# A change to a kernel

A Trainium2 kernel in raw Bass. Each change is traced through the code before it is run; then its result is given, and at the end why.

## The inputs

The reference program's inputs, by name, type and shape:

~~~text
x: float32 [4, 64, 256, 256]
L0_conv_z: float32 [1, 256, 33]
L0_conv_Xw1: float32 [33, 64]
L0_conv_Xb1: float32 [64]
L0_conv_Xw2: float32 [64, 64]
L0_conv_Xb2: float32 [64]
L0_conv_Xw3: float32 [64, 64]
L0_conv_Xb3: float32 [64]
L0_conv_Xwo: float32 [64, 64]
L0_conv_Xfreq: float32 [1, 64]
L0_conv_Yw1: float32 [33, 64]
L0_conv_Yb1: float32 [64]
L0_conv_Yw2: float32 [64, 64]
L0_conv_Yb2: float32 [64]
L0_conv_Yw3: float32 [64, 64]
L0_conv_Yb3: float32 [64]
L0_conv_Ywo: float32 [64, 64]
L0_conv_Yfreq: float32 [1, 64]
L0_conv_bias: float32 [64]
~~~

## The kernel

This version passes the check below.

~~~python
import math
from contextlib import ExitStack
import numpy as np
import concourse.bass as bass
from concourse import mybir
F32 = mybir.dt.float32
F32R = mybir.dt.float32r
ALU = mybir.AluOpType
ACT = mybir.ActivationFunctionType
P = 128
H = P
TWO_PI = 2.0 * math.pi
ROUND = 1.5 * 2.0 ** 23
PI_INSIDE = 3.1415925
LAYERS = 3
STEPS = 3
WARM_START = 5
WARM_LAYER = (2, 3, 3)
WARM_END = 18
KINDS = "TTTT"
TURN = len(KINDS)
PAIRS = 2 * TURN
def decay_table(seq, channels, fft_size):
    t = np.linspace(0.0, 1.0, seq).astype(np.float32)
    deltas = np.linspace(math.log(0.01) / 1.5, math.log(0.01) / 0.3, channels).astype(np.float32)
    decay = np.exp(-(t[None, :] * np.abs(deltas)[:, None])).astype(np.float32)
    return np.concatenate([decay, decay / np.float32(fft_size)], axis=0)
def backwards(ap):
    step, count = ap.ap[-1]
    return bass.AP(ap.tensor, ap.offset + step * (count - 1), [*ap.ap[:-1], [-step, count]])
def build_program(nc, x, xt, networks, bias, decay, out, E, ORDER, S):
    C = x.shape[0]
    assert S == 2 * H and 2 * C == P and 2 * ORDER == P and C % TURN == 0
    ITERS = C // TURN
    GROW = S + P
    TURNED = [c for c in range(TURN) if KINDS[c] == "T"]
    grev = nc.dram_tensor("filters_reversed", (P, GROW), F32, kind="Internal").ap()
    with ExitStack() as ctx:
        def sb(name, shape, dt=F32):
            return ctx.enter_context(nc.sbuf_tensor(name, shape, dt))
        def sem(name):
            return ctx.enter_context(nc.semaphore(name))
        nets = sb("nets", [P, 2, networks.shape[2]])
        zt = [nets[:, f, 0:H] for f in range(2)]
        weights = [[nets[:, f, H + l * ORDER:H + (l + 1) * ORDER] for l in range(LAYERS + 1)] for f in range(2)]
        cols = [nets[:, f, H + (LAYERS + 1) * ORDER:] for f in range(2)]
        rate = sb("rate", [P, 2])
        decay_sb = sb("decay_sb", [P, 2, H])
        bias_bc = sb("bias_bc", [P, C])
        turns = sb("turns", [P, 2, H])
        whole = sb("whole", [P, 2, H])
        rest = sb("rest", [P, 2, H])
        reduced = sb("reduced", [P, 2, H])
        hidden = sb("hidden", [P, 2, H])
        grow = sb("grow", [P, 2, H])
        idle = sb("idle", [P, 2 * S], mybir.dt.bfloat16)
        x_raw = sb("x_raw", [P, PAIRS, 2, 2, S])
        x_side = sb("x_side", [P, 2 * len(TURNED), 2, 2, S])
        y_out = sb("y_out", [P, PAIRS, 2, 2, S])
        x_hi = sb("x_hi", [P, 2, 2, S], F32R)
        x_lo = sb("x_lo", [P, 2, 2, S], F32R)
        z_hi = sb("z_hi", [P, 2, 2, 2, S], F32R)
        z_lo = sb("z_lo", [P, 2, 2, 2, S], F32R)
        z_raw = sb("z_raw", [P, 2, 2, S])
        t_stage = sb("t_stage", [P, TURN, 2, S])
        t_hi = sb("t_hi", [P, TURN, 2, S], F32R)
        t_lo = sb("t_lo", [P, TURN, 2, S], F32R)
        t_raw = sb("t_raw", [P, TURN, 2, H])
        psz = ctx.enter_context(nc.psum_tensor("psz", [P, 2, 2, 2, S], F32))
        psy = ctx.enter_context(nc.psum_tensor("psy", [P, 2, 2, 2, S], F32))
        idle_ready = sem("idle_ready")
        nets_landed = [sem(f"nets_landed{f}") for f in range(2)]
        rate_ready = sem("rate_ready")
        bias_landed = sem("bias_landed")
        tables_landed = sem("tables_landed")
        mlp_product = [sem(f"mlp_product{f}") for f in range(2)]
        mlp_step = [sem(f"mlp_step{f}") for f in range(2)]
        mlp_reduced = [sem(f"mlp_reduced{f}") for f in range(2)]
        mlp_sine = [sem(f"mlp_sine{f}") for f in range(2)]
        rows_ready = [sem(f"rows_ready{f}") for f in range(2)]
        rows_stored = [sem(f"rows_stored{f}") for f in range(2)]
        zeros_stored = sem("zeros_stored")
        x_landed = [sem(f"x_landed{q}") for q in range(PAIRS)]
        side_landed = [sem(f"side_landed{q}") for q in range(2 * len(TURNED))]
        t_landed = [sem(f"t_landed{c}") for c in range(TURN)]
        t_first_landed = sem("t_first_landed")
        y_stored = [sem(f"y_stored{q}") for q in range(PAIRS)]
        first_hi = sem("first_hi")
        first_raw = sem("first_raw")
        first_split = sem("first_split")
        t_hi_done = sem("t_hi_done")
        t_raw_done = sem("t_raw_done")
        t_split = sem("t_split")
        x_hi_done = sem("x_hi_done")
        x_split = sem("x_split")
        z_product = sem("z_product")
        z_hi_done = sem("z_hi_done")
        z_lo_done = sem("z_lo_done")
        y_product = sem("y_product")
        y_done = sem("y_done")
        halves = [slice(0, ORDER), slice(ORDER, P)]
        def layer_product(l, f):
            return psz[:, l % 2, f, 0, 0:H]
        def side_slot(q):
            return 2 * TURNED.index(q // 2) + q % 2
        block = ctx.enter_context(nc.Block())
        @block.sync
        def _(sp):
            def load_x(i, q):
                channel = TURN * i + q // 2
                src = x[bass.ds(channel, 1), q % 2, :, :].rearrange("o p e -> p (o e)")
                sp.dma_start(x_raw[:, q, :, :, :].rearrange("p a k j -> p (a k j)"), src).then_inc(x_landed[q], 16)
            def load_side(i, q):
                slot = side_slot(q)
                src = xt[bass.ds(len(TURNED) * i + slot // 2, 1), q % 2, :, :].rearrange("o p e -> p (o e)")
                dst = x_side[:, slot, :, :, :].rearrange("p h a r -> p (h a r)")
                sp.dma_start(dst, src).then_inc(side_landed[slot], 16)
            def store_y(i, q):
                channel = TURN * i + q // 2
                dst = out[bass.ds(channel, 1), q % 2, :, :].rearrange("o p e -> p (o e)")
                sp.dma_start(dst, y_out[:, q, :, :, :].rearrange("p a k j -> p (a k j)")).then_inc(y_stored[q], 16)
            def load_t(i, c):
                src = bass.AP(grev.tensor, (TURN * i + c) * GROW, [[1, P], [C * GROW, 2], [1, S]])
                sp.dma_start(t_stage[:, c, :, :], src).then_inc(t_landed[c], 16)
            def store_rows(f):
                for g, part in enumerate(halves):
                    dst = bass.AP(grev.tensor, f * C * GROW + g * H, [[GROW, C], [1, H]])
                    sp.dma_start(dst, grow[part, f, :]).then_inc(rows_stored[f], 16)
            for f in range(2):
                sp.dma_start(nets[:, f, :], networks[f, :, :]).then_inc(nets_landed[f], 16)
            sp.dma_start(decay_sb[:, :, :].rearrange("p f k -> p (f k)"), decay).then_inc(tables_landed, 16)
            sp.wait_ge(idle_ready, 1)
            dst = bass.AP(grev.tensor, S, [[GROW, P], [1, P]])
            sp.dma_start(dst, idle[:, 0:2 * P].bitcast(F32)).then_inc(zeros_stored, 16)
            sp.dma_start(bias_bc[:, :], bias.partition_broadcast(P)).then_inc(bias_landed, 16)
            for q in range(3):
                load_x(0, q)
            load_side(0, 0)
            sp.wait_ge(rows_ready[0], 1)
            store_rows(0)
            sp.wait_ge(rows_ready[1], 1)
            store_rows(1)
            sp.wait_ge(zeros_stored, 16)
            sp.wait_ge(rows_stored[0], 32)
            first = bass.AP(grev.tensor, 0, [[1, P], [1, S]])
            sp.dma_start(t_stage[:, 0, 0, :], first).then_inc(t_first_landed, 16)
            sp.wait_ge(rows_stored[1], 32)
            second = bass.AP(grev.tensor, C * GROW, [[1, P], [1, S]])
            sp.dma_start(t_stage[:, 0, 1, :], second).then_inc(t_landed[0], 16)
            load_t(0, 1)
            load_x(0, 3)
            load_side(0, 1)
            load_x(0, 4)
            load_t(0, 2)
            load_side(0, 2)
            load_x(0, 5)
            load_side(0, 3)
            load_t(0, 3)
            load_x(0, 6)
            load_side(0, 4)
            load_x(0, 7)
            for q in range(5, PAIRS):
                load_side(0, q)
            def iteration(i, last):
                for q in range(PAIRS):
                    if q % 2 == 0 and not last:
                        sp.wait_ge(t_split, TURN * i + q // 2 + 1)
                        sp.wait_ge(t_raw_done, TURN * i + q // 2 + 1)
                        load_t(i + 1, q // 2)
                    sp.wait_ge(y_done, 2 * PAIRS * i + 2 * q + 2)
                    store_y(i, q)
                    if not last:
                        load_x(i + 1, q)
                        if q // 2 in TURNED:
                            load_side(i + 1, q)
            with sp.Fori(0, ITERS - 1) as i:
                iteration(i, False)
            iteration(ITERS - 1, True)
            for q in range(PAIRS):
                sp.wait_ge(y_stored[q], 16 * (ITERS + 1))
        @block.tensor
        def _(pe):
            def warm_up(count):
                for _ in range(count):
                    pe.matmul(psy[:, 0, 0, :, :], idle[:, 0:P], idle[:, :], start=True, stop=True)
            pe.wait_ge(idle_ready, 1)
            warm_up(WARM_START)
            for l in range(LAYERS + 1):
                for f in range(2):
                    if l:
                        pe.wait_ge(mlp_sine[f], l)
                    else:
                        pe.wait_ge(nets_landed[f], 16)
                    for rows in halves:
                        k = slice(rows.start, rows.start + E) if l == 0 else rows
                        src = zt[f][k, :] if l == 0 else hidden[k, f, :]
                        mm = pe.matmul(layer_product(l, f)[rows, :], weights[f][l][k, :], src,
                                       start=True, stop=True)
                    mm.then_inc(mlp_product[f], 1)
                    if l < LAYERS:
                        warm_up(WARM_LAYER[l])
            warm_up(WARM_END)
            def product(ps, hi, lo, raw, c, f):
                pe.matmul(ps, hi, t_hi[:, c, f, :], start=True, stop=False)
                pe.matmul(ps, hi, t_lo[:, c, f, :], start=False, stop=False)
                pe.matmul(ps, lo, t_hi[:, c, f, :], start=False, stop=False)
                return pe.matmul(ps[:, 0:H], raw, t_raw[:, c, f, :], start=False, stop=True)
            def first_unit():
                ps, j = psz[:, 0, 0, 0, :], slice(0, P)
                pe.wait_ge(first_hi, 1)
                pe.matmul(ps, x_hi[:, 0, 0, j], t_hi[:, 0, 0, :], start=True, stop=False)
                pe.matmul(ps, x_lo[:, 0, 0, j], t_hi[:, 0, 0, :], start=False, stop=False)
                pe.wait_ge(first_raw, 1)
                pe.matmul(ps[:, 0:H], x_raw[:, 0, 0, 1, j], t_raw[:, 0, 0, :], start=False, stop=False)
                pe.wait_ge(first_split, 1)
                pe.matmul(ps, x_hi[:, 0, 0, j], t_lo[:, 0, 0, :], start=False, stop=True)
            def stage1(i, pair, first=False):
                q = pair % PAIRS
                s, c = q % 2, q // 2
                pe.wait_ge(x_split, PAIRS * i + pair + 1)
                if first:
                    first_unit()
                elif q % 2 == 0:
                    pe.wait_ge(t_split, TURN * i + pair // 2 + 1)
                    pe.wait_ge(t_raw_done, TURN * i + pair // 2 + 1)
                for a in range(2):
                    for jc in range(1 if first and a == 0 else 0, 2):
                        j = slice(jc * P, jc * P + P)
                        mm = product(psz[:, s, a, jc, :], x_hi[:, s, a, j], x_lo[:, s, a, j],
                                     x_raw[:, q, a, 1, j], c, 0)
                    mm.then_inc(z_product, 1)
            def stage2_data(i, q):
                s, c = q % 2, q // 2
                for a in range(2):
                    pe.wait_ge(z_lo_done, 2 * PAIRS * i + 2 * q + a + 1)
                    for ic in range(2):
                        r = slice(ic * P, ic * P + P)
                        mm = product(psy[:, s, a, ic, :], z_hi[:, s, 0, a, r], z_lo[:, s, 0, a, r],
                                     z_raw[:, s, a, r], c, 1)
                    mm.then_inc(y_product, 1)
            def stage2_filter(i, q):
                s, c = q % 2, q // 2
                far, near = slice(0, H), slice(H, S)
                pe.wait_ge(z_lo_done, 2 * PAIRS * i + 2 * q + 2)
                def terms(ps, taps, k, start, stop):
                    hi, lo = t_hi[:, c, 1, taps], t_lo[:, c, 1, taps]
                    pe.matmul(ps, hi, z_hi[:, s, k, :, :], start=start, stop=False)
                    pe.matmul(ps, lo, z_hi[:, s, k, :, :], start=False, stop=False)
                    return pe.matmul(ps, hi, z_lo[:, s, k, :, :], start=False, stop=stop)
                terms(psy[:, s, 0, :, :], near, 0, True, True).then_inc(y_product, 1)
                terms(psy[:, s, 1, :, :], far, 0, True, False)
                terms(psy[:, s, 1, :, :], near, 1, False, True).then_inc(y_product, 1)
            stage1(0, 0, first=True)
            pe.wait_ge(t_split, 1)
            pe.wait_ge(t_raw_done, 1)
            def iteration(i, last):
                for q in range(PAIRS):
                    if not last or q + 1 < PAIRS:
                        stage1(i, q + 1)
                    if KINDS[q // 2] == "D":
                        stage2_data(i, q)
                    else:
                        stage2_filter(i, q)
            with pe.Fori(0, ITERS - 1) as i:
                iteration(i, False)
            iteration(ITERS - 1, True)
        @block.scalar
        def _(act):
            for l in range(LAYERS):
                for f in range(2):
                    act.wait_ge(mlp_reduced[f], l + 1)
                    nc.scalar.activation(hidden[:, f, :], reduced[:, f, :], ACT.Sin,
                                         scale=2.0 * PI_INSIDE).then_inc(mlp_sine[f], 1)
            def split_t(i, c):
                act.wait_ge(t_landed[c % TURN], 16 * (i + c // TURN + 1))
                k = c % TURN
                nc.scalar.copy(t_hi[:, k, :, :], t_stage[:, k, :, :]).then_inc(t_hi_done, 1)
                nc.scalar.copy(t_raw[:, k, :, :], t_stage[:, k, :, H:S]).then_inc(t_raw_done, 1)
            def split_x(i, pair):
                q = pair % PAIRS
                act.wait_ge(x_landed[q], 16 * (i + pair // PAIRS + 1))
                nc.scalar.copy(x_hi[:, q % 2, :, :], x_raw[:, q, :, 0, :]).then_inc(x_hi_done, 1)
            def evacuate(i, pair):
                q = pair % PAIRS
                s = q % 2
                for a in range(2):
                    act.wait_ge(z_product, 2 * PAIRS * i + 2 * pair + a + 1)
                    if KINDS[q // 2] == "D":
                        nc.scalar.copy(z_raw[:, s, a, :], backwards(psz[:, s, a, 1, :]))
                        nc.scalar.copy(z_hi[:, s, 0, a, :], backwards(psz[:, s, a, 0, :])).then_inc(z_hi_done, 1)
                    else:
                        nc.scalar.copy(z_hi[:, s, :, a, :], psz[:, s, a, :, :]).then_inc(z_hi_done, 1)
            split_x(0, 0)
            split_x(0, 1)
            act.wait_ge(t_first_landed, 16)
            nc.scalar.copy(t_hi[:, 0, 0, :], t_stage[:, 0, 0, :]).then_inc(first_hi, 1)
            nc.scalar.copy(t_raw[:, 0, 0, :], t_stage[:, 0, 0, H:S]).then_inc(first_raw, 1)
            act.wait_ge(t_landed[0], 16)
            nc.scalar.copy(t_hi[:, 0, 1, :], t_stage[:, 0, 1, :]).then_inc(t_hi_done, 1)
            nc.scalar.copy(t_raw[:, 0, 1, :], t_stage[:, 0, 1, H:S]).then_inc(t_raw_done, 1)
            evacuate(0, 0)
            def iteration(i, last):
                for q in range(PAIRS):
                    if q % 2 == 0 and not (last and q // 2 + 1 >= TURN):
                        split_t(i, q // 2 + 1)
                    if not last or q + 2 < PAIRS:
                        split_x(i, q + 2)
                    if not last or q + 1 < PAIRS:
                        evacuate(i, q + 1)
            with act.Fori(0, ITERS - 1) as i:
                iteration(i, False)
            iteration(ITERS - 1, True)
        @block.vector
        def _(dve):
            nc.vector.memset(idle[:, :], 0.0).then_inc(idle_ready, 1)
            for q in range(PAIRS):
                dve.sem_inc(y_stored[q], 16)
            for f in range(2):
                dve.wait_ge(nets_landed[f], 16)
                nc.vector.tensor_scalar(rate[:, f:f + 1], cols[f][:, LAYERS:LAYERS + 1], 1.0 / TWO_PI, None,
                                        ALU.mult).then_inc(rate_ready, 1)
            for l in range(LAYERS):
                for f in range(2):
                    if l == 0:
                        dve.wait_ge(rate_ready, f + 1)
                    dve.wait_ge(mlp_product[f], l + 1)
                    nc.vector.tensor_scalar(turns[:, f, :], layer_product(l, f), cols[f][:, l:l + 1],
                                            rate[:, f:f + 1], ALU.add, ALU.mult).then_inc(mlp_step[f], 1)
                    dve.wait_ge(mlp_step[f], STEPS * l + 1)
                    nc.vector.tensor_scalar(whole[:, f, :], turns[:, f, :], ROUND, ROUND,
                                            ALU.add, ALU.subtract).then_inc(mlp_step[f], 1)
                    dve.wait_ge(mlp_step[f], STEPS * l + 2)
                    nc.vector.tensor_tensor(rest[:, f, :], turns[:, f, :], whole[:, f, :],
                                            ALU.subtract).then_inc(mlp_step[f], 1)
                    dve.wait_ge(mlp_step[f], STEPS * l + 3)
                    nc.vector.tensor_scalar(reduced[:, f, :], rest[:, f, :], 0.5, -0.5,
                                            ALU.min, ALU.max).then_inc(mlp_reduced[f], 1)
            dve.wait_ge(tables_landed, 16)
            for f in range(2):
                dve.wait_ge(mlp_product[f], LAYERS + 1)
                nc.vector.tensor_tensor(backwards(grow[:, f, :]), layer_product(LAYERS, f), decay_sb[:, f, :],
                                        ALU.mult).then_inc(rows_ready[f], 1)
            dve.wait_ge(bias_landed, 16)
            def split_t(i, c):
                dve.wait_ge(t_hi_done, TURN * i + c + 1)
                k = c % TURN
                nc.vector.tensor_tensor(t_lo[:, k, :, :], t_stage[:, k, :, :],
                                        t_hi[:, k, :, :].bitcast(F32), ALU.subtract).then_inc(t_split, 1)
            def split_x(i, pair):
                q = pair % PAIRS
                dve.wait_ge(x_hi_done, PAIRS * i + pair + 1)
                nc.vector.tensor_tensor(x_lo[:, q % 2, :, :], x_raw[:, q, :, 0, :],
                                        x_hi[:, q % 2, :, :].bitcast(F32), ALU.subtract).then_inc(x_split, 1)
            def split_z(i, pair):
                q = pair % PAIRS
                s = q % 2
                for a in range(2):
                    dve.wait_ge(z_hi_done, 2 * PAIRS * i + 2 * pair + a + 1)
                    if KINDS[q // 2] == "D":
                        nc.vector.tensor_tensor(z_lo[:, s, 0, a, :], backwards(psz[:, s, a, 0, :]),
                                                z_hi[:, s, 0, a, :].bitcast(F32),
                                                ALU.subtract).then_inc(z_lo_done, 1)
                    else:
                        nc.vector.tensor_tensor(z_lo[:, s, :, a, :], psz[:, s, a, :, :],
                                                z_hi[:, s, :, a, :].bitcast(F32),
                                                ALU.subtract).then_inc(z_lo_done, 1)
            def finish_y(i, q):
                s = q % 2
                scale = bias_bc[:, bass.ds(TURN * i + q // 2, 1)]
                dve.wait_ge(y_stored[q], 16 * (i + 1))
                if KINDS[q // 2] == "T":
                    dve.wait_ge(side_landed[side_slot(q)], 16 * (i + 1))
                for a in range(2):
                    dve.wait_ge(y_product, 2 * PAIRS * i + 2 * q + a + 1)
                    if KINDS[q // 2] == "D":
                        nc.vector.scalar_tensor_tensor(out=y_out[:, q, a, :, :], in0=x_raw[:, q, a, :, :],
                                                       scalar=scale, in1=backwards(psy[:, s, a, :, :]),
                                                       op0=ALU.mult, op1=ALU.add).then_inc(y_done, 1)
                    else:
                        nc.vector.scalar_tensor_tensor(out=y_out[:, q, a, :, :],
                                                       in0=x_side[:, side_slot(q), a, :, :],
                                                       scalar=scale, in1=psy[:, s, a, :, :],
                                                       op0=ALU.mult, op1=ALU.add).then_inc(y_done, 1)
            split_x(0, 0)
            split_x(0, 1)
            dve.wait_ge(first_hi, 1)
            nc.vector.tensor_tensor(t_lo[:, 0, 0, :], t_stage[:, 0, 0, :], t_hi[:, 0, 0, :].bitcast(F32),
                                    ALU.subtract).then_inc(first_split, 1)
            dve.wait_ge(t_hi_done, 1)
            nc.vector.tensor_tensor(t_lo[:, 0, 1, :], t_stage[:, 0, 1, :], t_hi[:, 0, 1, :].bitcast(F32),
                                    ALU.subtract).then_inc(t_split, 1)
            split_z(0, 0)
            def iteration(i, last):
                for q in range(PAIRS):
                    if q % 2 == 0 and not (last and q // 2 + 1 >= TURN):
                        split_t(i, q // 2 + 1)
                    if not last or q + 2 < PAIRS:
                        split_x(i, q + 2)
                    if not last or q + 1 < PAIRS:
                        split_z(i, q + 1)
                    finish_y(i, q)
            with dve.Fori(0, ITERS - 1) as i:
                iteration(i, False)
            iteration(ITERS - 1, True)
def kernel(**inputs):
    import concourse.bacc as _bacc
    from concourse.bass_utils import run_bass_kernel_spmd as _run
    nc = _bacc.Bacc("TRN2", target_bir_lowering=False, num_devices=1)
    arrays = {}
    def given(name, a):
        a = np.ascontiguousarray(a)
        arrays[name] = a
        return nc.dram_tensor(name, a.shape, mybir.dt.from_np(a.dtype), kind="ExternalInput").ap()
    x = np.asarray(inputs["x"])
    images, channels, seq, _ = x.shape
    turned = np.array([c for c in range(channels) if KINDS[c % TURN] == "T"])
    straight = np.array([c for c in range(channels) if KINDS[c % TURN] == "D"], int)
    x_pairs = x.reshape(2, 2, channels, 2, P, seq).transpose(2, 0, 4, 1, 3, 5)
    x_turned = x.reshape(2, 2, channels, seq, 2, P)[:, :, turned, ::-1, :, ::-1].transpose(2, 0, 5, 4, 1, 3)
    z_t = np.asarray(inputs["L0_conv_z"])[0].T
    embedding, order = z_t.shape[0], inputs["L0_conv_Xw2"].shape[0]
    networks = np.zeros((2, 2, order, H + (LAYERS + 1) * order + LAYERS + 1), np.float32)
    for n, f in enumerate("XY"):
        networks[n, 0, 0:embedding, 0:H] = z_t[:, H:]
        networks[n, 1, 0:embedding, 0:H] = z_t[:, :H]
        at = H
        for name in ("w1", "w2", "w3", "wo", "b1", "b2", "b3", "freq"):
            a = np.asarray(inputs[f"L0_conv_{f}{name}"])
            a = a if name[0] == "w" else a.reshape(-1, 1)
            networks[n, :, 0:a.shape[0], at:at + a.shape[1]] = a
            at += a.shape[1]
    decay = decay_table(seq, channels, 2 * seq).reshape(2, channels, 2, H)[:, :, ::-1].transpose(2, 1, 0, 3)
    args = [
        given("x_dram", x_pairs.reshape(channels, 2, P, 4 * seq)),
        given("x_turned_dram", x_turned.reshape(len(turned), 2, P, 4 * seq)),
        given("networks", networks.reshape(2, P, -1)),
        given("bias_dram", inputs["L0_conv_bias"]),
        given("decay", decay.reshape(P, seq)),
    ]
    out = nc.dram_tensor("out_dram", (channels, 2, P, 4 * seq), mybir.dt.from_np(x.dtype), kind="ExternalOutput").ap()
    build_program(nc, *args, out, embedding, order, seq)
    r = _run(nc, [arrays], core_ids=[0])
    y = np.asarray(r.results[0]["out_dram"])
    result = np.empty((2, 2, channels, seq, seq), y.dtype)
    d = y[straight].reshape(len(straight), 2, P, 2, 2, seq)
    result[:, :, straight] = d.transpose(1, 3, 0, 4, 2, 5).reshape(2, 2, len(straight), seq, seq)
    t = y[turned].reshape(len(turned), 2, P, 2, 2, seq)[:, :, ::-1, :, :, ::-1]
    result[:, :, turned] = t.transpose(1, 4, 0, 5, 3, 2).reshape(2, 2, len(turned), seq, seq)
    return result.reshape(images, channels, seq, seq)
~~~

## The check

Each version is built for the chip and then run in the instruction-level simulator with its race detector on. The run must end, and the outputs must be finite and agree with the reference within bounds. A version can fail by a data race, a semaphore race, a deadlock, NaN or inf, wrong values, a read of memory that it has not written, or a refusal by the build. The simulator fills memory that was never written with NaN and refuses most reads of bytes that still belong to an earlier tile.

## Change 1, to the kernel above

~~~diff
--- before.py
+++ after.py
@@ -14,7 +14,7 @@
 PI_INSIDE = 3.1415925
 LAYERS = 3
 STEPS = 3
-WARM_START = 5
+WARM_START = 4
 WARM_LAYER = (2, 3, 3)
 WARM_END = 18
 KINDS = "TTTT"
@@ -45,14 +45,14 @@
         weights = [[nets[:, f, H + l * ORDER:H + (l + 1) * ORDER] for l in range(LAYERS + 1)] for f in range(2)]
         cols = [nets[:, f, H + (LAYERS + 1) * ORDER:] for f in range(2)]
         rate = sb("rate", [P, 2])
-        decay_sb = sb("decay_sb", [P, 2, H])
+        decay_sb = sb("decay_sb", [C, 2, 2, H])
         bias_bc = sb("bias_bc", [P, C])
         turns = sb("turns", [P, 2, H])
         whole = sb("whole", [P, 2, H])
         rest = sb("rest", [P, 2, H])
         reduced = sb("reduced", [P, 2, H])
         hidden = sb("hidden", [P, 2, H])
-        grow = sb("grow", [P, 2, H])
+        grow = sb("grow", [C, 2, GROW])
         idle = sb("idle", [P, 2 * S], mybir.dt.bfloat16)
         x_raw = sb("x_raw", [P, PAIRS, 2, 2, S])
         x_side = sb("x_side", [P, 2 * len(TURNED), 2, 2, S])
@@ -79,7 +79,6 @@
         mlp_sine = [sem(f"mlp_sine{f}") for f in range(2)]
         rows_ready = [sem(f"rows_ready{f}") for f in range(2)]
         rows_stored = [sem(f"rows_stored{f}") for f in range(2)]
-        zeros_stored = sem("zeros_stored")
         x_landed = [sem(f"x_landed{q}") for q in range(PAIRS)]
         side_landed = [sem(f"side_landed{q}") for q in range(2 * len(TURNED))]
         t_landed = [sem(f"t_landed{c}") for c in range(TURN)]
@@ -101,6 +100,8 @@
         halves = [slice(0, ORDER), slice(ORDER, P)]
         def layer_product(l, f):
             return psz[:, l % 2, f, 0, 0:H]
+        def row_products(f):
+            return psz[0:C, :, f, 0, 0:H]
         def side_slot(q):
             return 2 * TURNED.index(q // 2) + q % 2
         block = ctx.enter_context(nc.Block())
@@ -123,35 +124,21 @@
                 src = bass.AP(grev.tensor, (TURN * i + c) * GROW, [[1, P], [C * GROW, 2], [1, S]])
                 sp.dma_start(t_stage[:, c, :, :], src).then_inc(t_landed[c], 16)
             def store_rows(f):
-                for g, part in enumerate(halves):
-                    dst = bass.AP(grev.tensor, f * C * GROW + g * H, [[GROW, C], [1, H]])
-                    sp.dma_start(dst, grow[part, f, :]).then_inc(rows_stored[f], 16)
+                sp.wait_ge(rows_ready[f], 2)
+                sp.dma_start(grev[f * C:f * C + C, :], grow[:, f, :]).then_inc(rows_stored[f], 16)
             for f in range(2):
                 sp.dma_start(nets[:, f, :], networks[f, :, :]).then_inc(nets_landed[f], 16)
-            sp.dma_start(decay_sb[:, :, :].rearrange("p f k -> p (f k)"), decay).then_inc(tables_landed, 16)
-            sp.wait_ge(idle_ready, 1)
-            dst = bass.AP(grev.tensor, S, [[GROW, P], [1, P]])
-            sp.dma_start(dst, idle[:, 0:2 * P].bitcast(F32)).then_inc(zeros_stored, 16)
+            sp.dma_start(decay_sb[:, :, :, :].rearrange("c f g k -> c (f g k)"), decay).then_inc(tables_landed, 16)
             sp.dma_start(bias_bc[:, :], bias.partition_broadcast(P)).then_inc(bias_landed, 16)
             for q in range(3):
                 load_x(0, q)
             load_side(0, 0)
-            sp.wait_ge(rows_ready[0], 1)
-            store_rows(0)
-            sp.wait_ge(rows_ready[1], 1)
-            store_rows(1)
-            sp.wait_ge(zeros_stored, 16)
-            sp.wait_ge(rows_stored[0], 32)
-            first = bass.AP(grev.tensor, 0, [[1, P], [1, S]])
-            sp.dma_start(t_stage[:, 0, 0, :], first).then_inc(t_first_landed, 16)
-            sp.wait_ge(rows_stored[1], 32)
-            second = bass.AP(grev.tensor, C * GROW, [[1, P], [1, S]])
-            sp.dma_start(t_stage[:, 0, 1, :], second).then_inc(t_landed[0], 16)
-            load_t(0, 1)
             load_x(0, 3)
             load_side(0, 1)
+            store_rows(0)
+            store_rows(1)
+            sp.wait_ge(t_first_landed, 16)
             load_x(0, 4)
-            load_t(0, 2)
             load_side(0, 2)
             load_x(0, 5)
             load_side(0, 3)
@@ -191,11 +178,11 @@
                         pe.wait_ge(mlp_sine[f], l)
                     else:
                         pe.wait_ge(nets_landed[f], 16)
-                    for rows in halves:
+                    for g, rows in enumerate(halves):
                         k = slice(rows.start, rows.start + E) if l == 0 else rows
                         src = zt[f][k, :] if l == 0 else hidden[k, f, :]
-                        mm = pe.matmul(layer_product(l, f)[rows, :], weights[f][l][k, :], src,
-                                       start=True, stop=True)
+                        to = row_products(f)[:, g, :] if l == LAYERS else layer_product(l, f)[rows, :]
+                        mm = pe.matmul(to, weights[f][l][k, :], src, start=True, stop=True)
                     mm.then_inc(mlp_product[f], 1)
                     if l < LAYERS:
                         warm_up(WARM_LAYER[l])
@@ -292,6 +279,15 @@
                         nc.scalar.copy(z_hi[:, s, :, a, :], psz[:, s, a, :, :]).then_inc(z_hi_done, 1)
             split_x(0, 0)
             split_x(0, 1)
+            act.wait_ge(rows_stored[0], 16)
+            first = bass.AP(grev.tensor, 0, [[1, P], [1, S]])
+            act.dma_start(t_stage[:, 0, 0, :], first).then_inc(t_first_landed, 16)
+            act.wait_ge(rows_stored[1], 16)
+            second = bass.AP(grev.tensor, C * GROW, [[1, P], [1, S]])
+            act.dma_start(t_stage[:, 0, 1, :], second).then_inc(t_landed[0], 16)
+            for c in range(1, 3):
+                src = bass.AP(grev.tensor, c * GROW, [[1, P], [C * GROW, 2], [1, S]])
+                act.dma_start(t_stage[:, c, :, :], src).then_inc(t_landed[c], 16)
             act.wait_ge(t_first_landed, 16)
             nc.scalar.copy(t_hi[:, 0, 0, :], t_stage[:, 0, 0, :]).then_inc(first_hi, 1)
             nc.scalar.copy(t_raw[:, 0, 0, :], t_stage[:, 0, 0, H:S]).then_inc(first_raw, 1)
@@ -313,6 +309,8 @@
         @block.vector
         def _(dve):
             nc.vector.memset(idle[:, :], 0.0).then_inc(idle_ready, 1)
+            for f in range(2):
+                nc.vector.memset(grow[:, f, S:GROW], 0.0).then_inc(rows_ready[f], 1)
             for q in range(PAIRS):
                 dve.sem_inc(y_stored[q], 16)
             for f in range(2):
@@ -338,7 +336,8 @@
             dve.wait_ge(tables_landed, 16)
             for f in range(2):
                 dve.wait_ge(mlp_product[f], LAYERS + 1)
-                nc.vector.tensor_tensor(backwards(grow[:, f, :]), layer_product(LAYERS, f), decay_sb[:, f, :],
+                row = backwards(grow[:, f, 0:S].rearrange("c (g k) -> c g k", g=2))
+                nc.vector.tensor_tensor(row, row_products(f), decay_sb[:, f, :, :],
                                         ALU.mult).then_inc(rows_ready[f], 1)
             dve.wait_ge(bias_landed, 16)
             def split_t(i, c):
@@ -429,13 +428,13 @@
             a = a if name[0] == "w" else a.reshape(-1, 1)
             networks[n, :, 0:a.shape[0], at:at + a.shape[1]] = a
             at += a.shape[1]
-    decay = decay_table(seq, channels, 2 * seq).reshape(2, channels, 2, H)[:, :, ::-1].transpose(2, 1, 0, 3)
+    decay = decay_table(seq, channels, 2 * seq).reshape(2, channels, 2, H)[:, :, ::-1].transpose(1, 0, 2, 3)
     args = [
         given("x_dram", x_pairs.reshape(channels, 2, P, 4 * seq)),
         given("x_turned_dram", x_turned.reshape(len(turned), 2, P, 4 * seq)),
         given("networks", networks.reshape(2, P, -1)),
         given("bias_dram", inputs["L0_conv_bias"]),
-        given("decay", decay.reshape(P, seq)),
+        given("decay", decay.reshape(channels, 2 * seq)),
     ]
     out = nc.dram_tensor("out_dram", (channels, 2, P, 4 * seq), mybir.dt.from_np(x.dtype), kind="ExternalOutput").ap()
     build_program(nc, *args, out, embedding, order, seq)
~~~

### Trace

1. Hunks, in order.
 - `WARM_START` goes from 5 to 4: dummy matmuls into psy.
 - `decay_sb` becomes [C, 2, 2, H] and `grow` becomes [C, 2, GROW].
 - `zeros_stored` is removed.
 - `row_products(f)` is added as psz[0:C, :, f, 0, 0:H].
 - `store_rows` becomes one DMA per f, behind `rows_ready[f]` at 2.
 - SP loses the zero store, its waits on `zeros_stored` and `rows_stored`, both first t loads, `load_t(0, 1)` and `load_t(0, 2)`. It gains a wait on `t_first_landed`.
 - The last layer's matmuls write `row_products(f)[:, g, :]`.
 - ACT gains waits on `rows_stored` at 16 and four DMAs.
 - DVE gains two memsets of the tail of grow, and its decay multiply is reshaped.
 - The host decay layout changes to (c, f, g, k).

2. Sizes: P=128, S=256, H=128, C=64, ORDER=64, GROW=384, TURN=4, ITERS=16. SBUF change per partition: `decay_sb` goes from 1024 to 2048 bytes and `grow` from 1024 to 3072. That is 3 KiB more. Buffers by bytes: nets is 2·(128+256+4)·4 = 3104. rate 8, bias_bc 256, turns through hidden 5·1024 = 5120, idle 1024. x_raw, x_side and y_out are 32768 each, 98304 together. x_hi and x_lo 8192, z_hi and z_lo 16384, z_raw 4096. t_stage, t_hi and t_lo 24576, t_raw 4096. With decay_sb and grow 5120, the sum is 170280 bytes, well below about 208 KiB.

3. The last layer's PSUM banks. Each psz[:, s, a] is 2·256·4 = 2048 bytes, one bank, numbered 2s+a. For f=0, g=0 writes bank 0 and g=1 writes bank 2; for f=1 they write banks 1 and 3. The g=1 matmul reads SBUF partitions 64 to 127 and writes partitions 0 to 63, so the two halves are different row tiles with the same column tile. The Trainium skill's PSUM page says that different row tiles must not write one bank at once. Here they have separate banks, so the question closes. Output is [64, 128], and the weight slice has 64 columns, which fits.

4. Are earlier readers of those banks finished? Layer 2 of f used bank f. Its DVE read precedes `mlp_step`, `mlp_reduced` and `mlp_sine[f]` at 3, which PE awaits through `pe.wait_ge(mlp_sine[f], l)`. Layer 1 used bank 2+f and was finished a layer before. Closed.

5. Can stage 1 overwrite bank 1 before DVE reads `row_products(1)`? `stage1(0, 0, first=True)` writes banks 0 and 1 after `pe.wait_ge(first_hi, 1)`. ACT's `first_hi` copy comes after `act.wait_ge(rows_stored[1], 16)`, which needs SP's store, which needs `rows_ready[1]` at 2, which the DVE multiply provides. The chain covers all four banks.

6. Operands of the multiply. Output row is grow[:, f, 0:256] viewed as [64, 2, 128], with the last dim reversed: element (g, k) lands at g·128 + 127 − k. The old store put the same value at `g * H`. Decay was (g, c, f, k) and is now (c, f, g, k) with the same reversal of g. One input is in PSUM and one in SBUF, both starting at partition 0, all F32. Values agree.

7. Tail of grow. The memsets write columns 256 to 383 and increment `rows_ready[f]` to 1. The multiply brings it to 2, and SP waits for 2. One engine produces both increments, and SP needs both. The store copies all 384 columns, so removing the zero DMA leaves no unwritten DRAM. `idle_ready` still has its PE reader.

8. Deadlock. SP issues its loads, then waits `rows_ready[0]` and `rows_ready[1]` at 2. DVE reaches these from nets, sine and tables, none behind SP's later work. SP then waits `t_first_landed`, which ACT issues after `x_landed[0]`, `x_landed[1]` and `rows_stored[0]`; those loads were already issued. ACT's wait on `rows_stored[1]` needs only SP's second store, issued before SP's wait. No cycle.

9. Who orders each read of grev against its writes? Writes are two SP DMAs: rows 0 to 63 (`rows_stored[0]`) and rows 64 to 127 (`rows_stored[1]`).
 - ACT `first` reads from row 0 after `rows_stored[0]` at 16. Fine.
 - ACT `second` and the loads for c=1 and 2 read after both waits. Fine.
 - SP's `load_t(0, 3)` survives unchanged after `load_side(0, 3)`. Its source starts at 3·GROW with a dim [C·GROW, 2], so it reads rows 3 and 67. SP's waits before it are `rows_ready[0]`, `rows_ready[1]`, and `sp.wait_ge(t_first_landed, 16)`.

10. Does `t_first_landed` imply the second store? ACT issues the DMA that increments it after `act.wait_ge(rows_stored[0], 16)` but before `act.wait_ge(rows_stored[1], 16)`. It proves only that rows 0 to 63 landed. `rows_ready[1]` at 2 proves that grow is computed, not stored. The removed line `sp.wait_ge(rows_stored[1], 32)` was SP's guard for row 67, and nothing replaces it.

11. Could sharing the SP queue order them? The Trainium skill's page on DMA bandwidth and descriptors states that a later DMA may read stale data although an earlier one was issued on the same engine and queue, and that only the completion semaphore gives the order. Loads of x and side in between carry no wait. So `grow[:, 1, :]` into grev rows 64 to 127 and the read of row 67 are unordered: a DRAM write against a read.

12. Remaining places. In the loop, SP `load_t(1, 0)` waits `t_split` at 1. That follows `t_landed[0]`, issued after `rows_stored[1]`, so later loads are ordered. `t_landed[1]` goes to 16 from ACT's DMA. SP's next increment of it comes after `t_split` at 2, hence after ACT's wait. At the last trip nothing changed. ACT's issued DMAs are plain F32 copies, which its hardware queue may issue.

13. Weighing. PSUM reuse, layout, counts and progress all hold. The fault is `load_t(0, 3)` on SP reading row 67 with no path from `rows_stored[1]`. It is missing on every schedule, so a race detector should report it even where timing gives right values. The remaining doubt is whether the detector treats one queue's DMAs as ordered. The forecast is a data race in DRAM on grev.

Verdict before the run: it fails with a data race (chance of passing: 8 in 100).

### Result

The version failed with a data race.

~~~text
RaceCondition: Single-core race (core 0)
READ(filters_reversed) without proper synchronization with prior op WRITE(filters_reversed) that updates rows_stored1 to 16, but this READ only waited on rows_stored1 >= 0. Both are SDMA packets (numbered per (queue, engine) ring, over the whole run, in the order their producers registered them): prior is packets on HWDGE queue of SP (qSPDynamicHW) engines 0,1,2,3,4,5,6,7,8,9,10,11,12,13,14,15 (#11 on engine 0); current is packets on HWDGE queue of SP (qSPDynamicHW) engines 0,1,2,3,4,5,6,7,8,9,10,11,12,13,14,15 (#16 on engine 0): the two DMAs spray these bytes over their engines differently (o [cut]
Prior Instruction I-65 :  SP DMACopy wait:S[rows_ready1]>=2 out=[dt.float32@filters_reversed_set+24576:[[384, 64], [1, 384]]] in=[dt.float32@grow_set+384:[[768, 64], [1, 384]]] queue=qSPDynamicHW mode=Copy oob_is_err=True cce_op=AluOpType.bypass single_packet=False ant_dge_precooked=False  update:S[rows_stored1]+=16
Current Instruction I-71 :  SP DMACopy out=[dt.float32@t_stage_set+1536:[[2048, 128], [256, 2], [1, 256]]] in=[dt.float32@filters_reversed_set+1152:[[1, 128], [24576, 2], [1, 256]]] queue=qSPDynamicHW mode=Copy oob_is_err=True cce_op=AluOpType.bypass single_packet=False ant_dge_precooked=True  update:S[t_landed3]+=16
~~~

## Why change 1 failed

Another version passed the same check. Against the failing version:

~~~diff
--- before.py
+++ after.py
@@ -99,9 +99,9 @@
         y_done = sem("y_done")
         halves = [slice(0, ORDER), slice(ORDER, P)]
         def layer_product(l, f):
-            return psz[:, l % 2, f, 0, 0:H]
+            return psz[:, f, l % 2, 0, 0:H]
         def row_products(f):
-            return psz[0:C, :, f, 0, 0:H]
+            return psz[0:C, f, :, 0, 0:H]
         def side_slot(q):
             return 2 * TURNED.index(q // 2) + q % 2
         block = ctx.enter_context(nc.Block())
@@ -142,6 +142,7 @@
             load_side(0, 2)
             load_x(0, 5)
             load_side(0, 3)
+            sp.wait_ge(rows_stored[1], 16)
             load_t(0, 3)
             load_x(0, 6)
             load_side(0, 4)
~~~

`store_rows(1)` writes `grow[:, 1, :]` into rows 64 to 127 of grev and raises `rows_stored[1]` to 16 when the data has landed. On the same SP queue `load_t(0, 3)` later reads offset 3·384 = 1152 with a second dim `[24576, 2]`. That covers part of row 3 and, 64 rows on, part of row 67. Between them SP waits only `sp.wait_ge(t_first_landed, 16)`. ACT issues that DMA after `act.wait_ge(rows_stored[0], 16)` but before `act.wait_ge(rows_stored[1], 16)`, so it vouches for rows 0 to 63 alone. The message names this pair, I-65 and I-71, and says the read waited on `rows_stored1 >= 0`.

In the passing kernel the read of row 67 was protected by SP's own `sp.wait_ge(rows_stored[1], 32)`, which the change moved to ACT at 16.

The deciding rule is in the Trainium skill's page on DMA bandwidth and descriptors: two DMAs on one queue are not ordered, and only the full completion count shows that data landed. The message adds that the two spray these bytes over their engines differently.

The repair puts `sp.wait_ge(rows_stored[1], 16)` before `load_t(0, 3)`. With one store per f, 16 is the full count, so it cures the fault. The passing version also swaps the bank indices in `layer_product` and `row_products`; those lines touch only PSUM, while the message names only `filters_reversed`, so they play no part in this fault. By that page a chip could read stale filter rows too; not run.

The trace in hindsight. The forecast was right. Steps 9 and 10 decided it: the surviving `load_t(0, 3)` reads rows 3 and 67, and `t_first_landed` "proves only that rows 0 to 63 landed". Step 11 supplied the rule that closes the escape through the shared SP queue. Recounted: the 170280 bytes, the four banks, the offset 1152 and the count 16 all agree with the code or the message. The result settles the doubt of step 13 for this pair: the detector does not treat these two DMAs of one SP queue as ordered. It does not settle how it treats two DMAs that spray alike.

To carry over. When waits and loads move from one issuing engine to another, list each DMA left behind on the first engine and check that every row it reads is covered by a wait on the full completion count of the store that wrote it, since sharing that store's queue does not order the read after the store.
